# Masked graph attention with global and self terms, residual and layernorm

A Trainium2 kernel in raw Bass, and a series of changes to it. Each change is traced through the code, then its result is given.

A preparation phase folds the query and key weights into one matrix, then loops over 8 blocks of 512 rows of `x` to build keys (`kt_hi`, `kt_lo`) and values (`val`), each split into a rounded part and a remainder. The main phase pipelines 32 row tiles of 128 through slots: PE computes scores into banks 0 and 1, GpSimd writes the mask bias into `score`, and DVE adds the two and takes the row maximum. One slot later ACT applies the exponential, PE transposes the weights and accumulates them against `val` in bank `O_BANK + par`, and two slots after the scores DVE's `finish` adds the global and self terms, normalises, takes the residual and writes `y[par]` for SP to store. Preparation buffers share SBUF bytes with main-phase buffers. Counting semaphores, one or a pair per kind of event, order the engines; inside the loops the counts are computed from the pair index `i`.

## The reference

~~~python
import numpy as np
import jax
import jax.numpy as jnp
def _softmax(x, axis=-1):
    return jax.nn.softmax(x, axis=axis)
def _gelu(x):
    return jax.nn.gelu(x, approximate=True)
def _silu(x):
    return jax.nn.silu(x)
def _sigmoid(x):
    return jax.nn.sigmoid(x)
def _layernorm(x, axis=-1, eps=1e-05):
    m = jnp.mean(x, axis=axis, keepdims=True)
    v = jnp.var(x, axis=axis, keepdims=True)
    return (x - m) / jnp.sqrt(v + eps)
def _scatter_add(tgt, idx, src, axis=0):
    return tgt.at[idx].add(src)
def _segment_sum(src, seg, n):
    return jax.ops.segment_sum(src, seg, n)
kernel_name = 'mk_adj_resnorm_d1_adj_r2_15dd5a'
def setup_inputs(seed: int=0):
    np.random.seed(seed)
    _w = jnp.asarray
    def _rec_inputs():
        import jax
        import jax.numpy as jnp
        _gk = jax.random.key(seed)
        x = -1.394e-06 + 0.9999 * jax.random.normal(jax.random.fold_in(_gk, 1), (4096, 256), jnp.float32)
        _a = jax.random.bernoulli(jax.random.fold_in(_gk, 2), 0.00390625, (4096, 4096))
        _a = jnp.logical_or(_a, jnp.swapaxes(_a, -1, -2))
        _a = jnp.logical_or(_a, jnp.eye(4096, dtype=bool))
        adj = _a
        return (x, adj)
    x, adj = _rec_inputs()
    def _L0_gnn_setup():
        import jax, jax.numpy as jnp
        import numpy as np
        import math
        N = 4096
        D_IN = 256
        LOCAL_D = 256
        GLOBAL_D = 256
        key = jax.random.key(seed)
        ks = jax.random.split(key, 16)
        s = 1.0 / math.sqrt(D_IN)
        adj = jax.random.bernoulli(ks[0], 0.01, (N, N))
        adj = adj | jnp.eye(N, dtype=bool)
        return {'adj_matrix': adj, 'x': jax.random.normal(ks[1], (N, D_IN), jnp.float32), 'masked_x': jax.random.normal(ks[2], (N, D_IN), jnp.float32), 'Wlq': jax.random.normal(ks[3], (D_IN, LOCAL_D), jnp.float32) * s, 'Wlk': jax.random.normal(ks[4], (D_IN, LOCAL_D), jnp.float32) * s, 'Wlv': jax.random.normal(ks[5], (D_IN, D_IN), jnp.float32) * s, 'blv': jax.random.normal(ks[6], (D_IN,), jnp.float32) * 0.01, 'Wgq': jax.random.normal(ks[7], (D_IN, GLOBAL_D), jnp.float32) * s, 'Wgk': jax.random.normal(ks[8], (D_IN, GLOBAL_D), jnp.float32) * s, 'Wgv': jax.random.normal(ks[9], (D_IN, D_IN), jnp.float32) * s, 'bgv': jax.random.normal(ks[10], (D_IN,), jnp.float32) * 0.01, 'Wes': jax.random.normal(ks[11], (D_IN, 1), jnp.float32) * s, 'Wev': jax.random.normal(ks[12], (D_IN, D_IN), jnp.float32) * s, 'bev': jax.random.normal(ks[13], (D_IN,), jnp.float32) * 0.01}
    _L0_gnn_all = _L0_gnn_setup()
    _L0_gnn_in = {k: v for k, v in _L0_gnn_all.items() if k in ('masked_x', 'Wlq', 'Wlk', 'Wlv', 'blv', 'Wgq', 'Wgk', 'Wgv', 'bgv', 'Wes', 'Wev', 'bev')}
    del _L0_gnn_all
    return {'x': x, 'adj': adj, 'L0_gnn_masked_x': _L0_gnn_in['masked_x'], 'L0_gnn_Wlq': _L0_gnn_in['Wlq'], 'L0_gnn_Wlk': _L0_gnn_in['Wlk'], 'L0_gnn_Wlv': _L0_gnn_in['Wlv'], 'L0_gnn_blv': _L0_gnn_in['blv'], 'L0_gnn_Wgq': _L0_gnn_in['Wgq'], 'L0_gnn_Wgk': _L0_gnn_in['Wgk'], 'L0_gnn_Wgv': _L0_gnn_in['Wgv'], 'L0_gnn_bgv': _L0_gnn_in['bgv'], 'L0_gnn_Wes': _L0_gnn_in['Wes'], 'L0_gnn_Wev': _L0_gnn_in['Wev'], 'L0_gnn_bev': _L0_gnn_in['bev']}
def reference(x, adj, L0_gnn_masked_x, L0_gnn_Wlq, L0_gnn_Wlk, L0_gnn_Wlv, L0_gnn_blv, L0_gnn_Wgq, L0_gnn_Wgk, L0_gnn_Wgv, L0_gnn_bgv, L0_gnn_Wes, L0_gnn_Wev, L0_gnn_bev):
    import jax
    import jax.numpy as jnp
    def _L0_gnn_ref(adj_matrix, x, masked_x, Wlq, Wlk, Wlv, blv, Wgq, Wgk, Wgv, bgv, Wes, Wev, bev):
        import jax, jax.numpy as jnp
        import numpy as np
        import math
        N = 4096
        D_IN = 256
        LOCAL_D = 256
        GLOBAL_D = 256
        scale = 1.0 / math.sqrt(D_IN)
        x_bar = jnp.mean(x, axis=0, keepdims=True)
        lQ = masked_x @ Wlq
        lK = x @ Wlk
        lV = x @ Wlv + blv
        gQ = masked_x @ Wgq
        gK = x_bar @ Wgk
        gV = x_bar @ Wgv + bgv
        es = masked_x @ Wes
        eV = masked_x @ Wev + bev
        local_scores = lQ @ lK.T * scale
        local_scores = jnp.where(adj_matrix, local_scores, jnp.float32(-1000000000.0))
        global_scores = gQ @ gK.T * scale
        max_score = jnp.maximum(jnp.max(local_scores, axis=1, keepdims=True), jnp.maximum(global_scores, es))
        le = jnp.exp(local_scores - max_score)
        ge = jnp.exp(global_scores - max_score)
        ee = jnp.exp(es - max_score)
        denom = jnp.sum(le, axis=-1, keepdims=True) + ge + ee
        res = le / denom @ lV + ge / denom * gV + ee / denom * eV
        x_recon = jnp.maximum(res, masked_x)
        return x_recon
    x = _layernorm(x + _L0_gnn_ref(adj, x, L0_gnn_masked_x, L0_gnn_Wlq, L0_gnn_Wlk, L0_gnn_Wlv, L0_gnn_blv, L0_gnn_Wgq, L0_gnn_Wgk, L0_gnn_Wgv, L0_gnn_bgv, L0_gnn_Wes, L0_gnn_Wev, L0_gnn_bev), axis=-1)
    return x
_drawn_inputs = setup_inputs
def setup_inputs(seed=0):
    import zlib
    import numpy as np
    out = dict(_drawn_inputs(seed))
    spreads = {}
    factors = {'L0_gnn_blv': 8.0,
     'L0_gnn_Wgq': 64.0,
     'L0_gnn_Wgk': 64.0,
     'L0_gnn_Wgv': 64.0,
     'L0_gnn_bgv': 64.0,
     'L0_gnn_Wes': 2.816,
     'L0_gnn_bev': 41.158}
    for name, (base, spread) in spreads.items():
        noise = np.random.default_rng([zlib.crc32(name.encode()), seed]).standard_normal(out[name].shape)
        drawn = base * np.exp(spread * noise) if base else spread * noise
        out[name] = jnp.asarray(drawn.astype(out[name].dtype))
    for name, factor in factors.items():
        out[name] = (out[name] * factor).astype(out[name].dtype)
    return out
~~~

## The kernel

This version passes the check below.

~~~python
from contextlib import ExitStack
import concourse.bass as bass
from concourse import mybir
from concourse.alu_op_type import AluOpType as ALU
F32 = mybir.dt.float32
F32R = mybir.dt.float32r
U8 = mybir.dt.uint8
ACT = mybir.ActivationFunctionType
AX_X = mybir.AxisListType.X
P = 128
N = 4096
D = 256
C = D // P
TILES = N // P
PAIRS = TILES // 2
KEYS = 512
BLOCKS = N // KEYS
SUB = KEYS // P
PIECES = 4
PIECE = N // PIECES
SCALE = D ** -0.5
MASKED = 1.0e9
LOWEST = -3.0e38
EPS = 1.0e-5
S_BANK, T_BANK, O_BANK, M_BANK, E_BANK = 0, 2, 4, 6, 7
def back(i, par, n):
    return i - (n + 1 - par) // 2, (par - n) % 2
def exists(i):
    return not isinstance(i, int) or 0 <= i < PAIRS
def at_least(engine, semaphore, value):
    if not isinstance(value, int) or value > 0:
        engine.wait_ge(semaphore, value)
def keep_apart(engine):
    engine.nop(nofuse=True)
def gnn_resnorm(nc, x, adj, masked_x, wlq, wlk, wlv, blv, wgq, wgk, wgv, bgv, wes, wev, bev, out):
    with ExitStack() as ctx:
        def sb(name, shape, dt, where=ctx):
            return where.enter_context(nc.sbuf_tensor(name, shape, dt))
        def sem(name):
            return ctx.enter_context(nc.semaphore(name))
        kt_hi = sb("kt_hi", [P, C, N], F32R)
        kt_lo = sb("kt_lo", [P, C, N], F32R)
        val = sb("val", [P, N // P, 2 * D], F32R)
        ident = sb("ident", [P, P], F32)
        we_hi = sb("we_hi", [P, C, D + 2], F32R)
        we_lo = sb("we_lo", [P, C, D + 2], F32R)
        bev_all = sb("bev_all", [P, D + 2], F32)
        gv = sb("gv", [P, D], F32)
        minus_half = sb("minus_half", [P, 1], F32)
        adj_in = [sb("adj_in0", [P, N], U8)]
        m_in = sb("m_in", [P, 2, D], F32)
        mt_hi = [sb(f"mt_hi{k}", [P, C, P], F32R) for k in range(2)]
        mt_lo = [sb(f"mt_lo{k}", [P, C, P], F32R) for k in range(2)]
        prep = ExitStack()
        x_in = [sb(f"x_in{k}", [P, SUB, D], F32, prep) for k in range(2)]
        xs_hi = [sb(f"xs_hi{k}", [P, C, KEYS], F32R, prep) for k in range(2)]
        xs_lo = [sb(f"xs_lo{k}", [P, C, KEYS], F32R, prep) for k in range(2)]
        raw = {k: sb(f"raw_{k}", [P, C, D], F32, prep) for k in ("wlq", "wlk", "wlv")}
        wk_t = sb("wk_t", [P, C, D], F32, prep)
        a_hi = sb("a_hi", [P, C, D], F32R, prep)
        a_lo = sb("a_lo", [P, C, D], F32R, prep)
        wv_hi = sb("wv_hi", [P, C, D], F32R, prep)
        wv_lo = sb("wv_lo", [P, C, D], F32R, prep)
        blv_all = sb("blv_all", [P, D], F32, prep)
        v_sum = sb("v_sum", [P, SUB, D], F32, prep)
        wq_t = sb("wq_t", [P, C, D], F32, prep)
        raw.update({k: sb(f"raw_{k}", [P, C, D], F32, prep) for k in ("wgq", "wgk", "wgv")})
        raw["we"] = sb("raw_we", [P, C, D + 2], F32, prep)
        bgv_all = sb("bgv_all", [P, D], F32, prep)
        xsum = sb("xsum", [P, C, BLOCKS], F32, prep)
        xtot = sb("xtot", [P, C], F32, prep)
        xmean = sb("xmean", [P, C, P], F32, prep)
        gk = sb("gk", [P, C], F32, prep)
        prep.close()
        score = [sb(f"score{k}", [P, N], F32) for k in range(2)]
        ev = [sb(f"ev{k}", [P, D + 2 + BLOCKS], F32) for k in range(2)]
        neg_max = [sb(f"neg_max{k}", [P, 1], F32) for k in range(2)]
        parts = [sb(f"parts{k}", [P, PIECES + 2], F32) for k in range(2)]
        adj_in.append(sb("adj_in1", [P, N], U8))
        den = sb("den", [P, 1], F32)
        rden = sb("rden", [P, 1], F32)
        stats = sb("stats", [P, 6], F32)
        mean_var = sb("mean_var", [P, 2], F32)
        var_eps = sb("var_eps", [P, 1], F32)
        rstd = sb("rstd", [P, 1], F32)
        acc = sb("acc", [P, D], F32)
        y = [sb(f"y{k}", [P, D], F32) for k in range(2)]
        spare = sb("spare", [P, 3 * D], F32)
        pt_hi = [sb(f"pt_hi{k}", [P, KEYS], F32R) for k in range(2)]
        pt_lo = [sb(f"pt_lo{k}", [P, KEYS], F32R) for k in range(2)]
        fin_in = [sb(f"fin_in{k}", [P, 2, D], F32) for k in range(2)]
        ps = ctx.enter_context(nc.psum_tensor("ps", [P, 8, KEYS], F32))
        consts_ready = sem("consts_ready")
        wl_loaded = sem("wl_loaded")
        wv_loaded = sem("wv_loaded")
        wg_loaded = sem("wg_loaded")
        x_loaded = [sem(f"x_loaded{k}") for k in range(2)]
        prep_pe = sem("prep_pe")
        prep_dve = sem("prep_dve")
        xt_ready = sem("xt_ready")
        xs_hi_ready = sem("xs_hi_ready")
        xs_ready = sem("xs_ready")
        v_ready = sem("v_ready")
        v_summed = sem("v_summed")
        v_hi_ready = sem("v_hi_ready")
        v_split = sem("v_split")
        k_ready = sem("k_ready")
        k_hi_ready = sem("k_hi_ready")
        k_split = sem("k_split")
        adj_loaded = [sem(f"adj_loaded{k}") for k in range(2)]
        m_loaded = sem("m_loaded")
        fin_loaded = [sem(f"fin_loaded{k}") for k in range(2)]
        out_stored = [sem(f"out_stored{k}") for k in range(2)]
        bias_ready = sem("bias_ready")
        s_ready = sem("s_ready")
        s_masked = sem("s_masked")
        max_ready = sem("max_ready")
        exp_ready = sem("exp_ready")
        ge_ready = sem("ge_ready")
        t_ready = sem("t_ready")
        pt_hi_ready = sem("pt_hi_ready")
        pt_ready = sem("pt_ready")
        pv_done = sem("pv_done")
        mt_ready = sem("mt_ready")
        mt_hi_ready = sem("mt_hi_ready")
        mt_split = sem("mt_split")
        e_ready = sem("e_ready")
        e_copied = sem("e_copied")
        den_ready = sem("den_ready")
        rden_ready = sem("rden_ready")
        gv_added = sem("gv_added")
        o_used = sem("o_used")
        ev_used = sem("ev_used")
        res_ready = sem("res_ready")
        fin_used = sem("fin_used")
        stats_ready = sem("stats_ready")
        mean_ready = sem("mean_ready")
        y_ready = sem("y_ready")
        var_ready = sem("var_ready")
        rstd_ready = sem("rstd_ready")
        block = ctx.enter_context(nc.Block())
        x_blocks = x.rearrange("(b a p) d -> b p a d", a=SUB, p=P)
        m_pairs = masked_x.rearrange("(i a p) d -> i p a d", a=2, p=P)
        m_tiles = masked_x.rearrange("(t p) d -> t p d", p=P)
        x_tiles = x.rearrange("(t p) d -> t p d", p=P)
        adj_tiles = adj.rearrange("(t p) n -> t p n", p=P)
        out_tiles = out.rearrange("(t p) d -> t p d", p=P)
        def rows_by_chunk(w):
            return w.rearrange("(r p) n -> p r n", p=P)
        def one_row(b):
            return b.rearrange("(a n) -> a n", a=1)
        @block.sync
        def _(sp):
            def load_x(b, par, i):
                sp.dma_start(x_in[par][:], x_blocks[b]).then_inc(x_loaded[par], 16)
            sp.dma_start(raw["wlq"][:], rows_by_chunk(wlq)).then_inc(wl_loaded, 16)
            sp.dma_start(raw["wlk"][:], rows_by_chunk(wlk)).then_inc(wl_loaded, 16)
            sp.dma_start(m_in[:], m_pairs[0]).then_inc(m_loaded, 16)
            load_x(0, 0, 0)
            sp.dma_start(raw["wlv"][:], rows_by_chunk(wlv)).then_inc(wv_loaded, 16)
            sp.dma_start(blv_all[:], one_row(blv).to_broadcast([P, D])).then_inc(wv_loaded, 16)
            sp.dma_start(bev_all[:, 0:D], one_row(bev).to_broadcast([P, D])).then_inc(wv_loaded, 16)
            load_x(1, 1, 0)
            for name, w in (("wgq", wgq), ("wgk", wgk), ("wgv", wgv)):
                sp.dma_start(raw[name][:], rows_by_chunk(w)).then_inc(wg_loaded, 16)
            sp.dma_start(raw["we"][:, :, 0:D], rows_by_chunk(wev)).then_inc(wg_loaded, 16)
            with nc.allow_non_contiguous_dma(reason="one column"):
                sp.dma_start(raw["we"][:, :, D + 1:D + 2], rows_by_chunk(wes)).then_inc(wg_loaded, 16)
            sp.dma_start(bgv_all[:], one_row(bgv).to_broadcast([P, D])).then_inc(wg_loaded, 16)
            with sp.Fori(0, BLOCKS // 2 - 1) as i:
                for par in range(2):
                    sp.wait_ge(xt_ready, 2 * i + par + 1)
                    load_x(2 * i + par + 2, par, i)
            sp.dma_start(adj_in[0][:], adj_tiles[0]).then_inc(adj_loaded[0], 16)
            sp.wait_ge(k_split, BLOCKS)
            sp.dma_start(adj_in[1][:], adj_tiles[1]).then_inc(adj_loaded[1], 16)
            def tile(i, par):
                t = 2 * i + par
                if exists(i + 1):
                    at_least(sp, bias_ready, PIECES * (t + 1))
                    sp.dma_start(adj_in[par][:], adj_tiles[t + 2]).then_inc(adj_loaded[par], 16)
                    if par == 0:
                        sp.wait_ge(mt_ready, i + 1)
                        sp.dma_start(m_in[:], m_pairs[i + 1]).then_inc(m_loaded, 16)
                if exists(i):
                    if isinstance(i, int) and t == 0:
                        sp.wait_ge(prep_dve, PREP_DVE)
                    at_least(sp, fin_used, t - 1)
                    sp.dma_start(fin_in[par][:, 0, :], m_tiles[t]).then_inc(fin_loaded[par], 16)
                    sp.dma_start(fin_in[par][:, 1, :], x_tiles[t]).then_inc(fin_loaded[par], 16)
                if exists(i - 1):
                    sp.wait_ge(y_ready, t - 1)
                    sp.dma_start(out_tiles[t - 2], y[par][:]).then_inc(out_stored[par], 16)
            for i in range(1):
                tile(i, 0)
                tile(i, 1)
            with sp.Fori(1, PAIRS - 1) as i:
                tile(i, 0)
                tile(i, 1)
            for i in (PAIRS - 1, PAIRS):
                tile(i, 0)
                tile(i, 1)
            for par in range(2):
                sp.wait_ge(out_stored[par], 16 * PAIRS)
        @block.gpsimd
        def _(gp):
            gp.memset(ident[:], 0.0).then_inc(consts_ready, 1)
            gp.wait_ge(consts_ready, 1)
            gp.affine_select(out=ident[:], in_=ident[:], compare_op=ALU.not_equal, fill=1.0, base=0,
                             pattern=[[-1, P]], channel_multiplier=1).then_inc(consts_ready, 1)
            gp.memset(minus_half[:], -0.5).then_inc(consts_ready, 1)
            gp.memset(bev_all[:, D:D + 2], 0.0).then_inc(consts_ready, 1)
            def bias(i, par, piece):
                t = 2 * i + par
                if piece == 0:
                    gp.wait_ge(adj_loaded[par], 16 * (i + 1))
                cols = slice(piece * PIECE, (piece + 1) * PIECE)
                if not isinstance(i, int) or i > 0:
                    gp.wait_ge(t_ready, BLOCKS * (t - 2) + (piece + 1) * BLOCKS // PIECES)
                elif piece == 0 and par == 0:
                    gp.wait_ge(k_split, BLOCKS)
                keep_apart(gp)
                gp.tensor_scalar(score[par][:, cols], adj_in[par][:, cols], -1.0, MASKED,
                                 ALU.add, ALU.mult).then_inc(bias_ready, 1)
            def inverse_deviation(i, par):
                t = 2 * i + par
                gp.wait_ge(mean_ready, t + 1)
                keep_apart(gp)
                gp.tensor_scalar(var_eps[:], mean_var[:, 1:2], EPS, 1.0, ALU.add,
                                 ALU.mult).then_inc(var_ready, 1)
                gp.wait_ge(var_ready, t + 1)
                gp.tensor_tensor(rstd[:], var_eps[:], minus_half[:], ALU.pow).then_inc(rstd_ready, 1)
            def tile(i, par):
                ni, npar = back(i, par, -1)
                fi, fpar = back(i, par, 2)
                if exists(ni):
                    bias(ni, npar, 0)
                    bias(ni, npar, 1)
                if exists(fi):
                    inverse_deviation(fi, fpar)
                if exists(ni):
                    bias(ni, npar, 2)
                    bias(ni, npar, 3)
            for piece in range(PIECES):
                bias(0, 0, piece)
            tile(0, 0)
            tile(0, 1)
            with gp.Fori(1, PAIRS - 1) as i:
                tile(i, 0)
                tile(i, 1)
            for i in (PAIRS - 1, PAIRS):
                tile(i, 0)
                tile(i, 1)
        @block.tensor
        def _(pe):
            def three_passes(o, w_hi, w_lo, m_hi, m_lo, start, stop):
                pe.matmul(o, w_hi, m_hi, start=start, stop=False, skip_group_check=True)
                pe.matmul(o, w_hi, m_lo, start=False, stop=False, skip_group_check=True)
                return pe.matmul(o, w_lo, m_hi, start=False, stop=stop, skip_group_check=True)
            def transpose_weight(w, bank):
                for cc in range(C):
                    for r in range(C):
                        last = pe.transpose(ps[:, bank, cc * D + r * P:cc * D + (r + 1) * P],
                                            w[:, r, cc * P:(cc + 1) * P], ident[:])
                return last
            def transpose_masked_x(i):
                pe.wait_ge(m_loaded, 16 * (i + 1))
                at_least(pe, mt_split, 2 * i)
                for cc in range(C):
                    for a in range(2):
                        last = pe.transpose(ps[:, M_BANK, cc * D + a * P:cc * D + (a + 1) * P],
                                            m_in[:, a, cc * P:(cc + 1) * P], ident[:])
                last.then_inc(mt_ready, 1)
            pe.wait_ge(consts_ready, 2)
            pe.wait_ge(wl_loaded, 32)
            transpose_weight(raw["wlq"], 4)
            transpose_weight(raw["wlk"], 5).then_inc(prep_pe, 1)
            transpose_masked_x(0)
            def x_transpose(b, par, i):
                pe.wait_ge(x_loaded[par], 16 * (i + 1))
                at_least(pe, xs_ready, b - 1)
                for cc in range(C):
                    for a in range(SUB):
                        last = pe.transpose(ps[:, 2 * par + cc, a * P:(a + 1) * P],
                                            x_in[par][:, a, cc * P:(cc + 1) * P], ident[:])
                last.then_inc(xt_ready, 1)
            def values(b, par):
                pe.wait_ge(xs_ready, b + 1)
                at_least(pe, v_summed, b)
                for a in range(SUB):
                    o = ps[:, O_BANK + a // 2, (a % 2) * D:(a % 2 + 1) * D]
                    rows = slice(a * P, (a + 1) * P)
                    for cc in range(C):
                        last = three_passes(o, xs_hi[par][:, cc, rows], xs_lo[par][:, cc, rows],
                                            wv_hi[:, cc, :], wv_lo[:, cc, :], cc == 0, cc == C - 1)
                last.then_inc(v_ready, 1)
            def keys(b, par):
                at_least(pe, k_split, b)
                for oc in range(C):
                    for cc in range(C):
                        cols = slice(oc * P, (oc + 1) * P)
                        last = three_passes(ps[:, M_BANK + oc, :], a_hi[:, cc, cols], a_lo[:, cc, cols],
                                            xs_hi[par][:, cc, :], xs_lo[par][:, cc, :], cc == 0,
                                            cc == C - 1)
                last.then_inc(k_ready, 1)
            x_transpose(0, 0, 0)
            pe.wait_ge(prep_dve, DVE_WT)
            for r in range(C):
                for cc in range(C):
                    last = pe.matmul(ps[:, 7, r * D:(r + 1) * D], wk_t[:, cc, r * P:(r + 1) * P],
                                     wq_t[:, cc, :], start=(cc == 0), stop=(cc == C - 1))
            last.then_inc(prep_pe, 1)
            pe.wait_ge(prep_dve, DVE_WV)
            x_transpose(1, 1, 0)
            values(0, 0)
            pe.wait_ge(prep_dve, DVE_A)
            pe.wait_ge(mt_split, 2)
            keys(0, 0)
            with pe.Fori(0, BLOCKS // 2 - 1) as i:
                x_transpose(2 * i + 2, 0, i + 1)
                values(2 * i + 1, 1)
                keys(2 * i + 1, 1)
                x_transpose(2 * i + 3, 1, i + 1)
                values(2 * i + 2, 0)
                keys(2 * i + 2, 0)
            values(BLOCKS - 1, 1)
            keys(BLOCKS - 1, 1)
            def global_key(j):
                if j == 0:
                    pe.wait_ge(wg_loaded, 16 * 6)
                    transpose_weight(raw["wgq"], 2)
                    pe.wait_ge(prep_dve, DVE_MEAN)
                    pe.wait_ge(v_split, BLOCKS)
                    for oc in range(C):
                        for cc in range(C):
                            pe.matmul(ps[:, 4, oc:oc + 1], raw["wgk"][:, cc, oc * P:(oc + 1) * P],
                                      xmean[:, cc, 0:1], start=(cc == 0), stop=(cc == C - 1))
                    for cc in range(C):
                        last = pe.matmul(ps[:, 5, 0:D], xmean[:, cc, :], raw["wgv"][:, cc, :],
                                         start=(cc == 0), stop=(cc == C - 1))
                    last.then_inc(prep_pe, 1)
                if j == 2:
                    pe.wait_ge(prep_dve, DVE_GK)
                    for oc in range(C):
                        for cc in range(C):
                            last = pe.matmul(ps[:, 3, oc:oc + 1], wq_t[:, cc, oc * P:(oc + 1) * P],
                                             gk[:, cc:cc + 1], start=(cc == 0), stop=(cc == C - 1))
                    last.then_inc(prep_pe, 1)
            def scores(i, par, j):
                s = 2 * BLOCKS * i + BLOCKS * par + j
                if j == 0:
                    pe.wait_ge(mt_split, 2 * i + par + 1)
                if isinstance(i, int) and i == 0 and par == 0:
                    pe.wait_ge(k_split, BLOCKS)
                at_least(pe, s_masked, s - 1)
                for cc in range(C):
                    block_keys = slice(j * KEYS, (j + 1) * KEYS)
                    last = three_passes(ps[:, S_BANK + j % 2, :], mt_hi[par][:, cc, :],
                                        mt_lo[par][:, cc, :], kt_hi[:, cc, block_keys],
                                        kt_lo[:, cc, block_keys], cc == 0, cc == C - 1)
                last.then_inc(s_ready, 1)
            def transpose_weights(i, par, g):
                u = 2 * BLOCKS * i + BLOCKS * par + g
                if g % 2 == 0:
                    pe.wait_ge(exp_ready, PIECES * (2 * i + par) + g * PIECES // BLOCKS + 1)
                at_least(pe, pt_ready, u - 1)
                for k in range(SUB):
                    last = pe.transpose(ps[:, T_BANK + g % 2, k * P:(k + 1) * P],
                                        score[par][:, g * KEYS + k * P:g * KEYS + (k + 1) * P],
                                        ident[:])
                last.then_inc(t_ready, 1)
            def weigh_values(i, par, g):
                u = 2 * BLOCKS * i + BLOCKS * par + g
                pe.wait_ge(pt_ready, u + 1)
                if g == 0:
                    at_least(pe, o_used, 2 * i + par - 1)
                for k in range(SUB):
                    chunk = g * SUB + k
                    w = slice(k * P, (k + 1) * P)
                    pe.matmul(ps[:, O_BANK + par, :], pt_hi[g % 2][:, w], val[:, chunk, :],
                              start=(chunk == 0), stop=False, skip_group_check=True)
                    last = pe.matmul(ps[:, O_BANK + par, 0:D], pt_lo[g % 2][:, w], val[:, chunk, 0:D],
                                     start=False, stop=(chunk == N // P - 1), skip_group_check=True)
                last.then_inc(pv_done, 1)
            def self_values(i, par):
                if isinstance(i, int) and i == 0 and par == 0:
                    pe.wait_ge(prep_dve, PREP_DVE)
                at_least(pe, e_copied, 2 * i + par)
                for cc in range(C):
                    last = three_passes(ps[:, E_BANK, 0:D + 2], mt_hi[par][:, cc, :],
                                        mt_lo[par][:, cc, :], we_hi[:, cc, :], we_lo[:, cc, :],
                                        cc == 0, cc == C - 1)
                last.then_inc(e_ready, 1)
            def slot(i, par, j):
                if exists(i):
                    scores(i, par, j)
                ti, tpar = back(i, par, 1 if j >= 1 else 2)
                if exists(ti):
                    transpose_weights(ti, tpar, (j - 1) % BLOCKS)
                vi, vpar = back(i, par, 1 if j >= 2 else 2)
                if exists(vi):
                    weigh_values(vi, vpar, (j - 2) % BLOCKS)
                if isinstance(i, int) and i == 0 and par == 0:
                    global_key(j)
                if j == 4 and exists(i):
                    self_values(i, par)
                if par == 1 and j == 5 and exists(i) and exists(i + 1):
                    transpose_masked_x(i + 1)
            def pair(i):
                for par in range(2):
                    for j in range(BLOCKS):
                        slot(i, par, j)
            pair(0)
            with pe.Fori(1, PAIRS - 1) as i:
                pair(i)
            pair(PAIRS - 1)
            pair(PAIRS)
        @block.scalar
        def _(act):
            def x_hi(b, par):
                act.wait_ge(xt_ready, b + 1)
                at_least(act, k_ready, b - 1)
                for cc in range(C):
                    last = act.activation(xs_hi[par][:, cc, :], ps[:, 2 * par + cc, :], ACT.Copy,
                                          accum_out=xsum[:, cc, bass.ds(b, 1)])
                last.then_inc(xs_hi_ready, 1)
            def v_hi(b, par):
                act.wait_ge(v_summed, b + 1)
                act.activation(val[:, bass.ds(b * SUB, SUB), 0:D], v_sum[:],
                               ACT.Copy).then_inc(v_hi_ready, 1)
            def k_hi(b, par):
                act.wait_ge(k_ready, b + 1)
                act.activation(kt_hi[:, :, bass.ds(b * KEYS, KEYS)], ps[:, M_BANK:M_BANK + 2, :],
                               ACT.Copy).then_inc(k_hi_ready, 1)
            x_hi(0, 0)
            x_hi(1, 1)
            v_hi(0, 0)
            k_hi(0, 0)
            with act.Fori(0, BLOCKS // 2 - 1) as i:
                x_hi(2 * i + 2, 0)
                v_hi(2 * i + 1, 1)
                k_hi(2 * i + 1, 1)
                x_hi(2 * i + 3, 1)
                v_hi(2 * i + 2, 0)
                k_hi(2 * i + 2, 0)
            v_hi(BLOCKS - 1, 1)
            k_hi(BLOCKS - 1, 1)
            def exps(i, par, piece):
                t = 2 * i + par
                if piece == 0:
                    act.wait_ge(max_ready, t + 1)
                    at_least(act, ev_used, t - 1)
                    act.activation(parts[par][:, PIECES:PIECES + 2], ev[par][:, D:D + 2], ACT.Exp,
                                   bias=neg_max[par][:]).then_inc(ge_ready, 1)
                cols = slice(piece * PIECE, (piece + 1) * PIECE)
                act.activation(score[par][:, cols], score[par][:, cols], ACT.Exp,
                               bias=neg_max[par][:],
                               accum_out=parts[par][:, piece:piece + 1]).then_inc(exp_ready, 1)
            def weights_hi(i, par, g):
                u = 2 * BLOCKS * i + BLOCKS * par + g
                act.wait_ge(t_ready, u + 1)
                at_least(act, pv_done, u - 1)
                act.activation(pt_hi[g % 2][:], ps[:, T_BANK + g % 2, :],
                               ACT.Copy).then_inc(pt_hi_ready, 1)
            def slot(i, par, j):
                pi, ppar = back(i, par, 1)
                if j < PIECES and exists(pi):
                    exps(pi, ppar, j)
                ti, tpar = back(i, par, 1 if j >= 1 else 2)
                if exists(ti):
                    weights_hi(ti, tpar, (j - 1) % BLOCKS)
            def pair(i):
                for par in range(2):
                    for j in range(BLOCKS):
                        slot(i, par, j)
            pair(0)
            with act.Fori(1, PAIRS - 1) as i:
                pair(i)
            pair(PAIRS - 1)
            pair(PAIRS)
        @block.vector
        def _(dve):
            def split_masked_x(i, par):
                t = 2 * i + par
                mine = ps[:, M_BANK, :].rearrange("p (c n) -> p c n", c=C)[:, :, par * P:(par + 1) * P]
                dve.wait_ge(mt_ready, i + 1)
                if not isinstance(i, int) or i > 0:
                    dve.wait_ge(s_ready, BLOCKS * (t - 1))
                dve.tensor_copy(mt_hi[par][:], mine).then_inc(mt_hi_ready, 1)
                dve.wait_ge(mt_hi_ready, t + 1)
                dve.tensor_tensor(mt_lo[par][:], mine, mt_hi[par][:].bitcast(F32),
                                  ALU.subtract).then_inc(mt_split, 1)
            steps = [0]
            def step(ins):
                steps[0] += 1
                ins.then_inc(prep_dve, 1)
                dve.wait_ge(prep_dve, steps[0])
            def at(mark):
                assert steps[0] == mark, (steps[0], mark)
            two = "p (c n) -> p c n"
            dve.wait_ge(prep_pe, 1)
            step(dve.tensor_copy(wq_t[:], ps[:, 4, :].rearrange(two, c=C)))
            step(dve.tensor_copy(wk_t[:], ps[:, 5, :].rearrange(two, c=C)))
            at(DVE_WT)
            dve.wait_ge(wv_loaded, 16 * 3)
            step(dve.tensor_copy(wv_hi[:], raw["wlv"][:]))
            step(dve.tensor_tensor(wv_lo[:], raw["wlv"][:], wv_hi[:].bitcast(F32), ALU.subtract))
            at(DVE_WV)
            def x_lo(b, par):
                dve.wait_ge(xs_hi_ready, b + 1)
                dve.tensor_tensor(xs_lo[par][:], ps[:, 2 * par:2 * par + 2, :],
                                  xs_hi[par][:].bitcast(F32), ALU.subtract).then_inc(xs_ready, 1)
            def v_add(b):
                dve.wait_ge(v_ready, b + 1)
                at_least(dve, v_split, b)
                dve.tensor_tensor(v_sum[:].rearrange("p (b a) n -> p b a n", a=2),
                                  ps[:, O_BANK:O_BANK + 2, :].rearrange("p b (a n) -> p b a n", a=2),
                                  blv_all[:].unsqueeze(1).unsqueeze(1).to_broadcast([P, 2, 2, D]),
                                  ALU.add).then_inc(v_summed, 1)
            def v_lo(b):
                dve.wait_ge(v_hi_ready, b + 1)
                chunks = bass.ds(b * SUB, SUB)
                dve.tensor_tensor(val[:, chunks, D:2 * D], v_sum[:], val[:, chunks, 0:D].bitcast(F32),
                                  ALU.subtract).then_inc(v_split, 1)
            def k_lo(b):
                dve.wait_ge(k_hi_ready, b + 1)
                cols = bass.ds(b * KEYS, KEYS)
                dve.tensor_tensor(kt_lo[:, :, cols], ps[:, M_BANK:M_BANK + 2, :],
                                  kt_hi[:, :, cols].bitcast(F32), ALU.subtract).then_inc(k_split, 1)
            x_lo(0, 0)
            dve.wait_ge(prep_pe, 2)
            a_psum = ps[:, 7, :].rearrange(two, c=C)
            step(dve.tensor_scalar(a_hi[:], a_psum, SCALE, None, ALU.mult))
            step(dve.scalar_tensor_tensor(a_lo[:], a_psum, SCALE, a_hi[:].bitcast(F32), ALU.mult,
                                          ALU.subtract))
            at(DVE_A)
            split_masked_x(0, 0)
            split_masked_x(0, 1)
            x_lo(1, 1)
            v_add(0)
            v_lo(0)
            k_lo(0)
            with dve.Fori(0, BLOCKS // 2 - 1) as i:
                x_lo(2 * i + 2, 0)
                v_add(2 * i + 1)
                v_lo(2 * i + 1)
                k_lo(2 * i + 1)
                x_lo(2 * i + 3, 1)
                v_add(2 * i + 2)
                v_lo(2 * i + 2)
                k_lo(2 * i + 2)
            v_add(BLOCKS - 1)
            v_lo(BLOCKS - 1)
            k_lo(BLOCKS - 1)
            def global_key(j):
                if j == 0:
                    step(dve.tensor_reduce(xtot[:], xsum[:], AX_X, ALU.add))
                    for cc in range(C):
                        step(dve.tensor_scalar(xmean[:, cc, :], xtot[:, cc:cc + 1].to_broadcast([P, P]),
                                               1.0 / N, None, ALU.mult))
                    at(DVE_MEAN)
                if j == 1:
                    dve.wait_ge(prep_pe, 3)
                    step(dve.tensor_copy(wq_t[:], ps[:, 2, :].rearrange(two, c=C)))
                    step(dve.tensor_copy(gk[:], ps[:, 4, 0:C]))
                    at(DVE_GK)
                    step(dve.tensor_tensor(gv[:], ps[:, 5, 0:D], bgv_all[:], ALU.add))
                if j == 3:
                    dve.wait_ge(prep_pe, 4)
                    step(dve.tensor_scalar(raw["we"][:, :, D:D + 1], ps[:, 3, 0:C].rearrange(
                        "p (c n) -> p c n", n=1), SCALE, None, ALU.mult))
                    step(dve.tensor_copy(we_hi[:], raw["we"][:]))
                    step(dve.tensor_tensor(we_lo[:], raw["we"][:], we_hi[:].bitcast(F32),
                                           ALU.subtract))
                    at(PREP_DVE)
            def mask_scores(i, par, j):
                s = 2 * BLOCKS * i + BLOCKS * par + j
                dve.wait_ge(s_ready, s + 1)
                if j % 2 == 0:
                    dve.wait_ge(bias_ready, PIECES * (2 * i + par) + j * PIECES // BLOCKS + 1)
                keep_apart(dve)
                mine = score[par][:, j * KEYS:(j + 1) * KEYS]
                dve.tensor_tensor_reduce(mine, ps[:, S_BANK + j % 2, :], mine, 1.0, LOWEST, ALU.add,
                                         ALU.max, ev[par][:, D + 2 + j:D + 3 + j]).then_inc(s_masked, 1)
            def row_max(i, par):
                t = 2 * i + par
                dve.wait_ge(s_masked, BLOCKS * (t + 1))
                dve.wait_ge(e_copied, t + 1)
                dve.tensor_reduce(neg_max[par][:], ev[par][:, D:], AX_X, ALU.max,
                                  negate=True).then_inc(max_ready, 1)
            def add_self_bias(i, par):
                t = 2 * i + par
                dve.wait_ge(e_ready, t + 1)
                at_least(dve, ev_used, t - 1)
                dve.tensor_tensor(ev[par][:, 0:D + 2], ps[:, E_BANK, 0:D + 2], bev_all[:],
                                  ALU.add).then_inc(e_copied, 1)
            def weights_lo(i, par, g):
                u = 2 * BLOCKS * i + BLOCKS * par + g
                dve.wait_ge(pt_hi_ready, u + 1)
                dve.tensor_tensor(pt_lo[g % 2][:], ps[:, T_BANK + g % 2, :],
                                  pt_hi[g % 2][:].bitcast(F32), ALU.subtract).then_inc(pt_ready, 1)
            def finish(i, par, j):
                t = 2 * i + par
                o = ps[:, O_BANK + par, :]
                m_row, x_row = fin_in[par][:, 0, :], fin_in[par][:, 1, :]
                if j == 2:
                    dve.wait_ge(exp_ready, PIECES * (t + 1))
                    dve.tensor_reduce(den[:], parts[par][:], AX_X, ALU.add).then_inc(den_ready, 1)
                    dve.wait_ge(den_ready, t + 1)
                    dve.reciprocal(rden[:], den[:]).then_inc(rden_ready, 1)
                    dve.wait_ge(pv_done, BLOCKS * (t + 1))
                    dve.scalar_tensor_tensor(acc[:], gv[:], parts[par][:, PIECES:PIECES + 1],
                                             o[:, 0:D], ALU.mult, ALU.add).then_inc(gv_added, 1)
                    dve.wait_ge(gv_added, t + 1)
                    dve.tensor_tensor(acc[:], o[:, D:2 * D], acc[:], ALU.add).then_inc(o_used, 1)
                if j == 3:
                    dve.wait_ge(o_used, t + 1)
                    dve.scalar_tensor_tensor(acc[:], ev[par][:, 0:D], parts[par][:, PIECES + 1:PIECES + 2],
                                             acc[:], ALU.mult, ALU.add).then_inc(ev_used, 1)
                    dve.wait_ge(ev_used, t + 1)
                    dve.wait_ge(rden_ready, t + 1)
                    dve.wait_ge(fin_loaded[par], 32 * (i + 1))
                    dve.scalar_tensor_tensor(acc[:], acc[:], rden[:], m_row, ALU.mult,
                                             ALU.max).then_inc(res_ready, 1)
                    dve.wait_ge(res_ready, t + 1)
                    dve.tensor_tensor(acc[:], acc[:], x_row, ALU.add).then_inc(fin_used, 1)
                if j == 4:
                    dve.wait_ge(fin_used, t + 1)
                    dve.bn_stats(stats[:], acc[:]).then_inc(stats_ready, 1)
                    dve.wait_ge(stats_ready, t + 1)
                    keep_apart(dve)
                    dve.bn_aggr(mean_var[:], stats[:]).then_inc(mean_ready, 1)
                if j == 6:
                    dve.wait_ge(rstd_ready, t + 1)
                    at_least(dve, out_stored[par], 16 * i)
                    dve.tensor_scalar(y[par][:], acc[:], mean_var[:, 0:1], rstd[:], ALU.subtract,
                                      ALU.mult).then_inc(y_ready, 1)
            def slot(i, par, j):
                if isinstance(i, int) and i == 0 and par == 0:
                    global_key(j)
                if par == 1 and j == 7 and exists(i) and exists(i + 1):
                    split_masked_x(i + 1, 0)
                if par == 0 and j == 1 and exists(i) and not (isinstance(i, int) and i == 0):
                    split_masked_x(i, 1)
                if exists(i):
                    mask_scores(i, par, j)
                    if j == BLOCKS - 1:
                        row_max(i, par)
                ti, tpar = back(i, par, 1 if j >= 1 else 2)
                if exists(ti):
                    weights_lo(ti, tpar, (j - 1) % BLOCKS)
                if j == 5 and exists(i):
                    add_self_bias(i, par)
                fi, fpar = back(i, par, 2)
                if exists(fi):
                    finish(fi, fpar, j)
            def pair(i):
                for par in range(2):
                    for j in range(BLOCKS):
                        slot(i, par, j)
            pair(0)
            with dve.Fori(1, PAIRS - 1) as i:
                pair(i)
            pair(PAIRS - 1)
            pair(PAIRS)
DVE_WT = 2
DVE_WV = 4
DVE_A = 6
DVE_MEAN = 9
DVE_GK = 11
PREP_DVE = 15
_INS = ['x', 'adj', 'L0_gnn_masked_x', 'L0_gnn_Wlq', 'L0_gnn_Wlk', 'L0_gnn_Wlv', 'L0_gnn_blv',
        'L0_gnn_Wgq', 'L0_gnn_Wgk', 'L0_gnn_Wgv', 'L0_gnn_bgv', 'L0_gnn_Wes', 'L0_gnn_Wev', 'L0_gnn_bev']
def kernel(**inputs):
    import numpy as _np
    import concourse.bacc as _bacc
    from concourse import mybir as _mybir
    from concourse.bass_utils import run_bass_kernel_spmd as _run
    nc = _bacc.Bacc("TRN2", target_bir_lowering=False, num_devices=1)
    arrays, args = {}, []
    for name in _INS:
        a = _np.ascontiguousarray(inputs[name])
        arrays[f"in_{name}_dram"] = a
        args.append(nc.dram_tensor(f"in_{name}_dram", a.shape, _mybir.dt.from_np(a.dtype), kind="ExternalInput").ap())
    o = nc.dram_tensor("out_0_dram", (N, D), F32, kind="ExternalOutput").ap()
    gnn_resnorm(nc, *args, o)
    r = _run(nc, [arrays], core_ids=[0])
    return r.results[0]["out_0_dram"]
~~~

## The check

Each version is built for the chip and then run in the instruction-level simulator with its race detector on. The run must end, and the outputs must be finite and agree with the reference within bounds. A version can fail by a data race (a PSUM bank conflict among them), a semaphore race, a deadlock, NaN or inf, wrong values, a read of memory that it has not written, or a refusal by the build. The simulator fills memory that was never written with NaN and refuses most reads of bytes that still belong to an earlier tile.

## Change 1, to the kernel above

~~~diff
--- before.py
+++ after.py
@@ -85,7 +85,6 @@
         rstd = sb("rstd", [P, 1], F32)
         acc = sb("acc", [P, D], F32)
         y = [sb(f"y{k}", [P, D], F32) for k in range(2)]
-        spare = sb("spare", [P, 3 * D], F32)
         pt_hi = [sb(f"pt_hi{k}", [P, KEYS], F32R) for k in range(2)]
         pt_lo = [sb(f"pt_lo{k}", [P, KEYS], F32R) for k in range(2)]
         fin_in = [sb(f"fin_in{k}", [P, 2, D], F32) for k in range(2)]
@@ -201,7 +200,7 @@
                 tile(i, 0)
                 tile(i, 1)
             for par in range(2):
-                sp.wait_ge(out_stored[par], 16 * PAIRS)
+                sp.wait_ge(out_stored[par], 16 * (PAIRS + 1))
         @block.gpsimd
         def _(gp):
             gp.memset(ident[:], 0.0).then_inc(consts_ready, 1)
@@ -449,7 +448,7 @@
                 t = 2 * i + par
                 if piece == 0:
                     act.wait_ge(max_ready, t + 1)
-                    at_least(act, ev_used, t - 1)
+                    at_least(act, ev_used, t)
                     act.activation(parts[par][:, PIECES:PIECES + 2], ev[par][:, D:D + 2], ACT.Exp,
                                    bias=neg_max[par][:]).then_inc(ge_ready, 1)
                 cols = slice(piece * PIECE, (piece + 1) * PIECE)
@@ -490,6 +489,10 @@
                 dve.wait_ge(mt_hi_ready, t + 1)
                 dve.tensor_tensor(mt_lo[par][:], mine, mt_hi[par][:].bitcast(F32),
                                   ALU.subtract).then_inc(mt_split, 1)
+            dve.memset(xtot[:, 0:1], 0.0).then_inc(o_used, 1)
+            dve.memset(xtot[:, 1:2], 0.0).then_inc(ev_used, 1)
+            for k in range(2):
+                dve.memset(gk[:, k:k + 1], 0.0).then_inc(out_stored[k], 16)
             steps = [0]
             def step(ins):
                 steps[0] += 1
@@ -591,7 +594,7 @@
             def add_self_bias(i, par):
                 t = 2 * i + par
                 dve.wait_ge(e_ready, t + 1)
-                at_least(dve, ev_used, t - 1)
+                at_least(dve, ev_used, t)
                 dve.tensor_tensor(ev[par][:, 0:D + 2], ps[:, E_BANK, 0:D + 2], bev_all[:],
                                   ALU.add).then_inc(e_copied, 1)
             def weights_lo(i, par, g):
@@ -614,10 +617,10 @@
                     dve.wait_ge(gv_added, t + 1)
                     dve.tensor_tensor(acc[:], o[:, D:2 * D], acc[:], ALU.add).then_inc(o_used, 1)
                 if j == 3:
-                    dve.wait_ge(o_used, t + 1)
+                    dve.wait_ge(o_used, t + 2)
                     dve.scalar_tensor_tensor(acc[:], ev[par][:, 0:D], parts[par][:, PIECES + 1:PIECES + 2],
                                              acc[:], ALU.mult, ALU.add).then_inc(ev_used, 1)
-                    dve.wait_ge(ev_used, t + 1)
+                    dve.wait_ge(ev_used, t + 2)
                     dve.wait_ge(rden_ready, t + 1)
                     dve.wait_ge(fin_loaded[par], 32 * (i + 1))
                     dve.scalar_tensor_tensor(acc[:], acc[:], rden[:], m_row, ALU.mult,
@@ -632,7 +635,7 @@
                     dve.bn_aggr(mean_var[:], stats[:]).then_inc(mean_ready, 1)
                 if j == 6:
                     dve.wait_ge(rstd_ready, t + 1)
-                    at_least(dve, out_stored[par], 16 * i)
+                    at_least(dve, out_stored[par], 16 * (i + 1))
                     dve.tensor_scalar(y[par][:], acc[:], mean_var[:, 0:1], rstd[:], ALU.subtract,
                                       ALU.mult).then_inc(y_ready, 1)
             def slot(i, par, j):
~~~

The change starts `o_used`, `ev_used` and `out_stored` one unit higher through memsets, raises all their waits except the one in `weigh_values`, and deletes `spare`. Two things are to be checked: whether `weigh_values` writes `O_BANK + par` only after `finish` has read the earlier tile there, and whether `pt_hi`, `pt_lo` and `fin_in` at their new addresses are written only after preparation buffers sharing those bytes are finished with.

Call slot t the one with `2 * i + par` = t. `weigh_values` for tile t waits for `o_used` at t - 1, and the memset supplies one of those, so this wait covers tiles only up to t - 3. The same call waits for `pt_ready` at 8 * t + 1, raised by `weights_lo` in DVE's slot t + 1. In slot t DVE has already waited, in `finish` of tile t - 2, for `o_used` at (t - 2) + 2 = t, which is the memset plus t - 1 tiles. Both reads of `O_BANK + par` are over before that `weights_lo` is issued.

Deleting `spare` moves the three pairs down 3072 bytes per partition. By declared sizes they now lie over `v_sum`, `wq_t`, the raw `wgq`, `wgk`, `wgv` and part of `raw["we"]`. `v_sum` is finished at `v_split` 8, awaited by PE in `global_key(0)`. The rest is finished at `prep_dve` 15, behind `prep_pe` 4. PE awaits 15 in `self_values`, before the first `t_ready` releases `pt_hi` and then `pt_lo`; SP awaits it before loading `fin_in`.

Verdict: it passes the check.

Result: the version passed the check.

## Change 2, on top of change 1

~~~diff
--- before.py
+++ after.py
@@ -36,26 +36,31 @@
     with ExitStack() as ctx:
         def sb(name, shape, dt, where=ctx):
             return where.enter_context(nc.sbuf_tensor(name, shape, dt))
+        moved = {}
+        def sb2(name, shape, where):
+            with nc.sbuf_tensor(name + "_bits", shape, F32R) as bits:
+                moved[name] = bits
+            return where.enter_context(nc.sbuf_tensor(name, shape, F32))
         def sem(name):
             return ctx.enter_context(nc.semaphore(name))
         kt_hi = sb("kt_hi", [P, C, N], F32R)
         kt_lo = sb("kt_lo", [P, C, N], F32R)
         val = sb("val", [P, N // P, 2 * D], F32R)
-        ident = sb("ident", [P, P], F32)
+        ident = sb2("ident", [P, P], ctx)
         we_hi = sb("we_hi", [P, C, D + 2], F32R)
         we_lo = sb("we_lo", [P, C, D + 2], F32R)
         bev_all = sb("bev_all", [P, D + 2], F32)
         gv = sb("gv", [P, D], F32)
         minus_half = sb("minus_half", [P, 1], F32)
         adj_in = [sb("adj_in0", [P, N], U8)]
-        m_in = sb("m_in", [P, 2, D], F32)
+        m_in = sb2("m_in", [P, 2, D], ctx)
         mt_hi = [sb(f"mt_hi{k}", [P, C, P], F32R) for k in range(2)]
         mt_lo = [sb(f"mt_lo{k}", [P, C, P], F32R) for k in range(2)]
         prep = ExitStack()
-        x_in = [sb(f"x_in{k}", [P, SUB, D], F32, prep) for k in range(2)]
+        x_in = [sb2(f"x_in{k}", [P, SUB, D], prep) for k in range(2)]
         xs_hi = [sb(f"xs_hi{k}", [P, C, KEYS], F32R, prep) for k in range(2)]
         xs_lo = [sb(f"xs_lo{k}", [P, C, KEYS], F32R, prep) for k in range(2)]
-        raw = {k: sb(f"raw_{k}", [P, C, D], F32, prep) for k in ("wlq", "wlk", "wlv")}
+        raw = {k: sb2(f"raw_{k}", [P, C, D], prep) for k in ("wlq", "wlk", "wlv")}
         wk_t = sb("wk_t", [P, C, D], F32, prep)
         a_hi = sb("a_hi", [P, C, D], F32R, prep)
         a_lo = sb("a_lo", [P, C, D], F32R, prep)
@@ -64,7 +69,7 @@
         blv_all = sb("blv_all", [P, D], F32, prep)
         v_sum = sb("v_sum", [P, SUB, D], F32, prep)
         wq_t = sb("wq_t", [P, C, D], F32, prep)
-        raw.update({k: sb(f"raw_{k}", [P, C, D], F32, prep) for k in ("wgq", "wgk", "wgv")})
+        raw.update({k: sb2(f"raw_{k}", [P, C, D], prep) for k in ("wgq", "wgk", "wgv")})
         raw["we"] = sb("raw_we", [P, C, D + 2], F32, prep)
         bgv_all = sb("bgv_all", [P, D], F32, prep)
         xsum = sb("xsum", [P, C, BLOCKS], F32, prep)
@@ -72,7 +77,7 @@
         xmean = sb("xmean", [P, C, P], F32, prep)
         gk = sb("gk", [P, C], F32, prep)
         prep.close()
-        score = [sb(f"score{k}", [P, N], F32) for k in range(2)]
+        score = [sb2(f"score{k}", [P, N], ctx) for k in range(2)]
         ev = [sb(f"ev{k}", [P, D + 2 + BLOCKS], F32) for k in range(2)]
         neg_max = [sb(f"neg_max{k}", [P, 1], F32) for k in range(2)]
         parts = [sb(f"parts{k}", [P, PIECES + 2], F32) for k in range(2)]
@@ -256,32 +261,34 @@
                 pe.matmul(o, w_hi, m_hi, start=start, stop=False, skip_group_check=True)
                 pe.matmul(o, w_hi, m_lo, start=False, stop=False, skip_group_check=True)
                 return pe.matmul(o, w_lo, m_hi, start=False, stop=stop, skip_group_check=True)
+            def transpose(o, in_):
+                return pe.transpose(o.bitcast(F32R), in_, moved["ident"][:])
             def transpose_weight(w, bank):
                 for cc in range(C):
                     for r in range(C):
-                        last = pe.transpose(ps[:, bank, cc * D + r * P:cc * D + (r + 1) * P],
-                                            w[:, r, cc * P:(cc + 1) * P], ident[:])
+                        last = transpose(ps[:, bank, cc * D + r * P:cc * D + (r + 1) * P],
+                                         moved["raw_" + w][:, r, cc * P:(cc + 1) * P])
                 return last
             def transpose_masked_x(i):
                 pe.wait_ge(m_loaded, 16 * (i + 1))
                 at_least(pe, mt_split, 2 * i)
                 for cc in range(C):
                     for a in range(2):
-                        last = pe.transpose(ps[:, M_BANK, cc * D + a * P:cc * D + (a + 1) * P],
-                                            m_in[:, a, cc * P:(cc + 1) * P], ident[:])
+                        last = transpose(ps[:, M_BANK, cc * D + a * P:cc * D + (a + 1) * P],
+                                         moved["m_in"][:, a, cc * P:(cc + 1) * P])
                 last.then_inc(mt_ready, 1)
             pe.wait_ge(consts_ready, 2)
             pe.wait_ge(wl_loaded, 32)
-            transpose_weight(raw["wlq"], 4)
-            transpose_weight(raw["wlk"], 5).then_inc(prep_pe, 1)
+            transpose_weight("wlq", 4)
+            transpose_weight("wlk", 5).then_inc(prep_pe, 1)
             transpose_masked_x(0)
             def x_transpose(b, par, i):
                 pe.wait_ge(x_loaded[par], 16 * (i + 1))
                 at_least(pe, xs_ready, b - 1)
                 for cc in range(C):
                     for a in range(SUB):
-                        last = pe.transpose(ps[:, 2 * par + cc, a * P:(a + 1) * P],
-                                            x_in[par][:, a, cc * P:(cc + 1) * P], ident[:])
+                        last = transpose(ps[:, 2 * par + cc, a * P:(a + 1) * P],
+                                         moved[f"x_in{par}"][:, a, cc * P:(cc + 1) * P])
                 last.then_inc(xt_ready, 1)
             def values(b, par):
                 pe.wait_ge(xs_ready, b + 1)
@@ -327,7 +334,7 @@
             def global_key(j):
                 if j == 0:
                     pe.wait_ge(wg_loaded, 16 * 6)
-                    transpose_weight(raw["wgq"], 2)
+                    transpose_weight("wgq", 2)
                     pe.wait_ge(prep_dve, DVE_MEAN)
                     pe.wait_ge(v_split, BLOCKS)
                     for oc in range(C):
@@ -364,15 +371,14 @@
                     pe.wait_ge(exp_ready, PIECES * (2 * i + par) + g * PIECES // BLOCKS + 1)
                 at_least(pe, pt_ready, u - 1)
                 for k in range(SUB):
-                    last = pe.transpose(ps[:, T_BANK + g % 2, k * P:(k + 1) * P],
-                                        score[par][:, g * KEYS + k * P:g * KEYS + (k + 1) * P],
-                                        ident[:])
+                    last = transpose(ps[:, T_BANK + g % 2, k * P:(k + 1) * P],
+                                     moved[f"score{par}"][:, g * KEYS + k * P:g * KEYS + (k + 1) * P])
                 last.then_inc(t_ready, 1)
             def weigh_values(i, par, g):
                 u = 2 * BLOCKS * i + BLOCKS * par + g
                 pe.wait_ge(pt_ready, u + 1)
                 if g == 0:
-                    at_least(pe, o_used, 2 * i + par - 1)
+                    at_least(pe, o_used, 2 * i + par)
                 for k in range(SUB):
                     chunk = g * SUB + k
                     w = slice(k * P, (k + 1) * P)
~~~

The change runs the PE transposes as F32R through second tensors kept in `moved`, and raises the `o_used` wait in `weigh_values` by one. Two things are to be checked: whether every tensor in `moved` occupies exactly the bytes of the F32 buffer that is filled under its name, and whether an F32R transpose with `moved["ident"]` delivers to `ps` the values its readers need.

`sb2` opens `name + "_bits"` in a `with`, keeps the handle in `moved` and leaves the `with`, which releases that tensor; the F32 tensor is allocated next. Both dtypes take 4 bytes, so `ident_bits` and `ident` cover the same 128 * 4 = 512 bytes per partition, and those bytes now belong to `ident`. GpSimd fills them by `gp.memset(ident[:], 0.0)` and `affine_select`, both through `ident`; no instruction writes `ident_bits`. After `consts_ready` 2, the first transpose of `transpose_weight("wlq", 4)` reads `moved["ident"][:]`, a released and never written tensor over bytes that `ident` owns. The check refuses that read.

For the second place, a PE transpose writes its input dtype uncast, so no dtype cast would stand on the way to `ps`; the run stops before its values matter. `raw_wlq_bits` in the same instruction, and later the `m_in`, `x_in` and `score` handles, are released in the same way; this transpose is the first to read any of them. What breaks here is the simulator's ownership rule: a chip reads by address and would find the bytes of `ident` there.

Verdict: it reads memory that it has not written, or goes out of bounds.

Result: the version read memory that it had not written, or went out of bounds.

~~~text
RuntimeError: Attempt to read data for sbuf tensor ident_bits (id: 9) accessed memory that's potentially conflicting with
  - ident (line 43, 
~~~

## Change 3, to the kernel above

~~~diff
--- before.py
+++ after.py
@@ -351,7 +351,7 @@
                 if j == 0:
                     pe.wait_ge(mt_split, 2 * i + par + 1)
                 if isinstance(i, int) and i == 0 and par == 0:
-                    pe.wait_ge(k_split, BLOCKS)
+                    pe.wait_ge(k_split, j + 1)
                 at_least(pe, s_masked, s - 1)
                 for cc in range(C):
                     block_keys = slice(j * KEYS, (j + 1) * KEYS)
@@ -373,7 +373,7 @@
                 u = 2 * BLOCKS * i + BLOCKS * par + g
                 pe.wait_ge(pt_ready, u + 1)
                 if g == 0:
-                    at_least(pe, o_used, 2 * i + par - 1)
+                    at_least(pe, o_used, 2 * i + par)
                 for k in range(SUB):
                     chunk = g * SUB + k
                     w = slice(k * P, (k + 1) * P)
~~~

The change makes the first tile's `scores` wait for `k_split` at `j + 1` instead of `BLOCKS`, and raises the `o_used` wait in `weigh_values` by one. Two things are to be checked: whether each key block and PSUM bank that the first tile touches is ready and free at its lower `k_split` count, and whether `finish` can reach the higher `o_used` count without waiting on the held `weigh_values`.

`scores` for tile 0 stands behind `keys(BLOCKS - 1, 1)` on PE, which has waited for `k_split` at 7. Each `k_lo` raises it once per block, so `j + 1` means block j of `kt_hi` and `kt_lo` is complete. Banks 0 and 1 were last read by `x_lo(6, 0)`, and `values(BLOCKS - 1, 1)` has waited for `xs_ready` at 8. From j = 2, `s_masked` must be 1; that `mask_scores` needs `bias_ready`, which GpSimd raises only after `gp.wait_ge(k_split, BLOCKS)`. `self_values` at j = 4 therefore writes bank 7 after `k_lo(7)` has read it.

`weigh_values` for tile t now needs `finish` of tile t - 1 to have raised `o_used` to t. PE is held in slot t + 1 (`2 * i + par`), j = 2, having already issued that slot's `scores` and `transpose_weights`. DVE's `mask_scores` and `weights_lo` there use those. ACT's `weights_hi` asks `pv_done` for 8 * t, and so does `finish`; tile t - 1's last `weigh_values`, at j = 1, supplies it. Nothing that this `finish` needs waits on the held call.

Verdict: it passes the check.

Result: the version passed the check.

## Change 4, on top of change 1

~~~diff
--- before.py
+++ after.py
@@ -90,7 +90,8 @@
         fin_in = [sb(f"fin_in{k}", [P, 2, D], F32) for k in range(2)]
         ps = ctx.enter_context(nc.psum_tensor("ps", [P, 8, KEYS], F32))
         consts_ready = sem("consts_ready")
-        wl_loaded = sem("wl_loaded")
+        wlq_loaded = sem("wlq_loaded")
+        wlk_loaded = sem("wlk_loaded")
         wv_loaded = sem("wv_loaded")
         wg_loaded = sem("wg_loaded")
         x_loaded = [sem(f"x_loaded{k}") for k in range(2)]
@@ -152,8 +153,8 @@
         def _(sp):
             def load_x(b, par, i):
                 sp.dma_start(x_in[par][:], x_blocks[b]).then_inc(x_loaded[par], 16)
-            sp.dma_start(raw["wlq"][:], rows_by_chunk(wlq)).then_inc(wl_loaded, 16)
-            sp.dma_start(raw["wlk"][:], rows_by_chunk(wlk)).then_inc(wl_loaded, 16)
+            sp.dma_start(raw["wlq"][:], rows_by_chunk(wlq)).then_inc(wlq_loaded, 16)
+            sp.dma_start(raw["wlk"][:], rows_by_chunk(wlk)).then_inc(wlk_loaded, 16)
             sp.dma_start(m_in[:], m_pairs[0]).then_inc(m_loaded, 16)
             load_x(0, 0, 0)
             sp.dma_start(raw["wlv"][:], rows_by_chunk(wlv)).then_inc(wv_loaded, 16)
@@ -271,8 +272,9 @@
                                             m_in[:, a, cc * P:(cc + 1) * P], ident[:])
                 last.then_inc(mt_ready, 1)
             pe.wait_ge(consts_ready, 2)
-            pe.wait_ge(wl_loaded, 32)
+            pe.wait_ge(wlq_loaded, 16)
             transpose_weight(raw["wlq"], 4)
+            pe.wait_ge(wlk_loaded, 16)
             transpose_weight(raw["wlk"], 5).then_inc(prep_pe, 1)
             transpose_masked_x(0)
             def x_transpose(b, par, i):
@@ -324,20 +326,19 @@
                 keys(2 * i + 2, 0)
             values(BLOCKS - 1, 1)
             keys(BLOCKS - 1, 1)
+            pe.wait_ge(wg_loaded, 16 * 6)
+            transpose_weight(raw["wgq"], 2)
+            pe.wait_ge(prep_dve, DVE_MEAN)
+            pe.wait_ge(v_summed, BLOCKS)
+            for oc in range(C):
+                for cc in range(C):
+                    pe.matmul(ps[:, 4, oc:oc + 1], raw["wgk"][:, cc, oc * P:(oc + 1) * P],
+                              xmean[:, cc, 0:1], start=(cc == 0), stop=(cc == C - 1))
+            for cc in range(C):
+                last = pe.matmul(ps[:, 5, 0:D], xmean[:, cc, :], raw["wgv"][:, cc, :],
+                                 start=(cc == 0), stop=(cc == C - 1))
+            last.then_inc(prep_pe, 1)
             def global_key(j):
-                if j == 0:
-                    pe.wait_ge(wg_loaded, 16 * 6)
-                    transpose_weight(raw["wgq"], 2)
-                    pe.wait_ge(prep_dve, DVE_MEAN)
-                    pe.wait_ge(v_split, BLOCKS)
-                    for oc in range(C):
-                        for cc in range(C):
-                            pe.matmul(ps[:, 4, oc:oc + 1], raw["wgk"][:, cc, oc * P:(oc + 1) * P],
-                                      xmean[:, cc, 0:1], start=(cc == 0), stop=(cc == C - 1))
-                    for cc in range(C):
-                        last = pe.matmul(ps[:, 5, 0:D], xmean[:, cc, :], raw["wgv"][:, cc, :],
-                                         start=(cc == 0), stop=(cc == C - 1))
-                    last.then_inc(prep_pe, 1)
                 if j == 2:
                     pe.wait_ge(prep_dve, DVE_GK)
                     for oc in range(C):
@@ -350,7 +351,7 @@
                 if j == 0:
                     pe.wait_ge(mt_split, 2 * i + par + 1)
                 if isinstance(i, int) and i == 0 and par == 0:
-                    pe.wait_ge(k_split, BLOCKS)
+                    pe.wait_ge(k_split, j + 1)
                 at_least(pe, s_masked, s - 1)
                 for cc in range(C):
                     block_keys = slice(j * KEYS, (j + 1) * KEYS)
@@ -372,7 +373,7 @@
                 u = 2 * BLOCKS * i + BLOCKS * par + g
                 pe.wait_ge(pt_ready, u + 1)
                 if g == 0:
-                    at_least(pe, o_used, 2 * i + par - 1)
+                    at_least(pe, o_used, 2 * i + par)
                 for k in range(SUB):
                     chunk = g * SUB + k
                     w = slice(k * P, (k + 1) * P)
~~~

The change splits `wl_loaded` in two, moves the first `global_key` part on PE ahead of the scores with a `v_summed` wait, and alters the `k_split` and `o_used` waits. Two things are to be checked: whether banks 2, 4 and 5 have been fully read before the moved instructions write them, and whether `k_split` at `j + 1` covers all that the first tile's `scores` reads and overwrites.

Bank 2 was last filled by `x_transpose` of block 7 and read by `x_hi(7, 1)` and `x_lo(7, 1)`; `values(BLOCKS - 1, 1)`, ahead of the moved code on PE, waits for `xs_ready` at 8. Banks 4 and 5 hold the output of `values`, whose only reader is `v_add`, which raises `v_summed` itself; `v_hi` and `v_lo` read `v_sum` instead. At 8 the last `v_add` is over. The wait for `prep_dve` at 9 can be met, because DVE's last `v_add`, `v_lo` and `k_lo` need only `values` and `keys` already issued and ACT's `v_hi` and `k_hi`, which follow from those.

DVE's steps 7 to 9 stand in its `global_key(0)`, behind `k_lo(BLOCKS - 1)`. The Trainium skill (PSUM — Partial Sum Buffer) gives VectorE a strict FIFO queue, so once PE passes `prep_dve` 9, all 8 `v_lo` and `k_lo` are done: `val` and every key block are complete and banks 6 and 7 are read. `j + 1` is met for every j. Banks 0 and 1, which `scores` overwrites, were released by `xs_ready` 8, and from j = 2 on by `s_masked` at j - 1.

Verdict: it passes the check.

Result: the version passed the check.

## Change 5, on top of change 4

~~~diff
--- before.py
+++ after.py
@@ -351,7 +351,7 @@
                 if j == 0:
                     pe.wait_ge(mt_split, 2 * i + par + 1)
                 if isinstance(i, int) and i == 0 and par == 0:
-                    pe.wait_ge(k_split, j + 1)
+                    pe.wait_ge(k_split, BLOCKS)
                 at_least(pe, s_masked, s - 1)
                 for cc in range(C):
                     block_keys = slice(j * KEYS, (j + 1) * KEYS)
@@ -373,7 +373,7 @@
                 u = 2 * BLOCKS * i + BLOCKS * par + g
                 pe.wait_ge(pt_ready, u + 1)
                 if g == 0:
-                    at_least(pe, o_used, 2 * i + par)
+                    at_least(pe, o_used, 2 * i + par - 1)
                 for k in range(SUB):
                     chunk = g * SUB + k
                     w = slice(k * P, (k + 1) * P)
@@ -553,16 +553,15 @@
                 v_add(2 * i + 2)
                 v_lo(2 * i + 2)
                 k_lo(2 * i + 2)
+            step(dve.tensor_reduce(xtot[:], xsum[:], AX_X, ALU.add))
+            for cc in range(C):
+                step(dve.tensor_scalar(xmean[:, cc, :], xtot[:, cc:cc + 1].to_broadcast([P, P]),
+                                       1.0 / N, None, ALU.mult))
+            at(DVE_MEAN)
             v_add(BLOCKS - 1)
             v_lo(BLOCKS - 1)
             k_lo(BLOCKS - 1)
             def global_key(j):
-                if j == 0:
-                    step(dve.tensor_reduce(xtot[:], xsum[:], AX_X, ALU.add))
-                    for cc in range(C):
-                        step(dve.tensor_scalar(xmean[:, cc, :], xtot[:, cc:cc + 1].to_broadcast([P, P]),
-                                               1.0 / N, None, ALU.mult))
-                    at(DVE_MEAN)
                 if j == 1:
                     dve.wait_ge(prep_pe, 3)
                     step(dve.tensor_copy(wq_t[:], ps[:, 2, :].rearrange(two, c=C)))
~~~

The change moves the DVE computation of `xtot` and `xmean` ahead of the last `v_add`, restores the `k_split` wait to `BLOCKS`, and lowers the `o_used` wait in `weigh_values` by one. Two things are to be checked: whether all `BLOCKS` columns of `xsum` are written before the moved `tensor_reduce` reads them, and whether `finish` has read `O_BANK + par` before `weigh_values` writes it again.

Column b of `xsum` is written by `accum_out` in `x_hi(b, par)`. Its second activation raises `xs_hi_ready`, the first standing ahead of it on ACT's strict FIFO queue, and `x_lo(b, par)` waits for b + 1. `x_lo` of blocks 0 and 1 precedes the `Fori`, whose 3 trips run blocks 2 to 7. The moved `tensor_reduce` follows the loop, so DVE has passed `xs_hi_ready` at 8 and all 8 columns are in place. The steps keep numbers 7 to 9, as `at(DVE_MEAN)` asserts, and `scores` waits for the last `k_lo`, which stands behind the last `v_lo` on DVE, through `k_split` at 8.

`weigh_values` of tile t waits for `o_used` at t - 1, which the memset and tiles 0 to t - 3 meet. It also waits for `pt_ready` at 8 * t + 1, raised by `weights_lo` in DVE's slot t + 1 (`2 * i + par`). In slot t, `finish` of tile t - 2 made DVE wait for `o_used` at (t - 2) + 2 = t, reached only when `o[:, D:2 * D]` has been read; `gv_added` already covered `o[:, 0:D]`.

Verdict: it passes the check.

Result: the version passed the check.

## Change 6, on top of change 1

~~~diff
--- before.py
+++ after.py
@@ -372,7 +372,7 @@
                 u = 2 * BLOCKS * i + BLOCKS * par + g
                 pe.wait_ge(pt_ready, u + 1)
                 if g == 0:
-                    at_least(pe, o_used, 2 * i + par - 1)
+                    at_least(pe, o_used, 2 * i + par)
                 for k in range(SUB):
                     chunk = g * SUB + k
                     w = slice(k * P, (k + 1) * P)
@@ -635,7 +635,7 @@
                     dve.bn_aggr(mean_var[:], stats[:]).then_inc(mean_ready, 1)
                 if j == 6:
                     dve.wait_ge(rstd_ready, t + 1)
-                    at_least(dve, out_stored[par], 16 * (i + 1))
+                    at_least(dve, out_stored[par], 16 * i)
                     dve.tensor_scalar(y[par][:], acc[:], mean_var[:, 0:1], rstd[:], ALU.subtract,
                                       ALU.mult).then_inc(y_ready, 1)
             def slot(i, par, j):
~~~

The change raises the `o_used` wait in `weigh_values` by one and lowers the `out_stored` wait before the write of `y[par]` by 16. Two things are to be checked: whether `finish` can supply the higher `o_used` count without needing the `weigh_values` that waits for it, and whether the previous store from `y[par]` has completed before `finish` writes that buffer again.

In the version it starts from, a memset puts `o_used` at 1 and `finish` adds 1 per tile, so tile t - 2 brings it to t, the count `weigh_values` for tile t now needs. That `finish` runs in DVE's slot t (`2 * i + par`) and needs `pv_done` at 8 * (t - 1), from tile t - 2's own `weigh_values`. The held call stands in PE's slot t + 1, so no circle forms.

A memset also puts `out_stored[par]` at 16. Before `y[par]` is written, i stores have used it, and completing them makes 16 * (i + 1). The wait at `16 * i` leaves the last store uncovered. Through tile 28 another chain orders it: GpSimd raises `rstd_ready` after `bias` awaited the `adj_in` load of tile t + 3, queued behind that store. The Trainium skill (DMA: Bandwidth & Descriptors) says a later descriptor's completion guarantees earlier reads on its engine's queue. Tile 29 has no tile 32 to load, so its write of `y[1]` races the store still reading it.

Verdict: it fails with a data race.

Result: the version failed with a data race.

~~~text
RaceCondition: Single-core race (core 0)
WRITE(y1) without proper synchronization with prior op READ(y1) that updates out_stored1 to 240, but this WRITE only waited on out_stored1 >= 224. The prior op is SDMA packets on HWDGE queue of SP (qSPDynamicHW) engines 0,1,2,3,4,5,6,7,8,9,10,11,12,13,14,15 (#154 on engine 0).
Prior Instruction I-169 :  SP DMACopy out=[dt.float32@out_0_dram_set:R[SP_tmp_167][[256, 128], [1, 256]], R64[SP_bcreg1_lo:SP_bcreg1_hi]] in=[dt.float32@y1_set:[[256, 128], [1, 256]], R64[SP_bcreg1_lo:SP_bcreg1_hi]] queue=qSPDynamicHW mode=Copy oob_is_err=True cce_op=AluOpType.bypass single_packet=False ant_dge_precooked=True  update:S[out_stored1]+=16
[cut]
~~~
